# A change to a kernel

A Trainium2 kernel in raw Bass. Each change is traced through the code before it is run; then its result is given, and at the end why.

## The inputs

From the reference program:

~~~python
kernel_name = 'mk_hybrid_d1_jaxref_r8_5a811f'
~~~

The reference program's inputs, by name, type and shape:

~~~text
L0_attn_a_u: float32 [16, 256, 128]
L0_attn_a_w_in: float32 [128, 384]
L0_attn_a_b_in: float32 [384]
L0_attn_a_sf_w: float32 [384, 3]
L0_attn_a_sf_b: float32 [384]
L0_attn_a_f_w1: float32 [3, 64]
L0_attn_a_f_b1: float32 [64]
L0_attn_a_freq1: float32 [64]
L0_attn_a_f_w2: float32 [64, 64]
L0_attn_a_f_b2: float32 [64]
L0_attn_a_freq2: float32 [64]
L0_attn_a_f_w3: float32 [64, 64]
L0_attn_a_f_b3: float32 [64]
L0_attn_a_freq3: float32 [64]
L0_attn_a_f_wout: float32 [64, 128]
L0_attn_a_filt_bias: float32 [128]
L0_attn_a_w_out: float32 [128, 128]
L0_attn_a_b_out: float32 [128]
L0_attn_b_w_attn: float32 [128, 384]
L0_attn_b_w_proj: float32 [128, 128]
L0_ffn_gate_w: float32 [128, 8]
L0_ffn_sh_gate: float32 [128, 256]
L0_ffn_sh_up: float32 [128, 256]
L0_ffn_sh_down: float32 [256, 128]
L0_ffn_rt_gate: float32 [8, 128, 256]
L0_ffn_rt_up: float32 [8, 128, 256]
L0_ffn_rt_down: float32 [8, 256, 128]
~~~

## The kernel

This version passes the check below. Parts that the changes do not touch are left out, as marked.

~~~python
from contextlib import ExitStack
import numpy as np
import concourse.bass as bass
from concourse import mybir
F32 = mybir.dt.float32
BF16 = mybir.dt.bfloat16
I32 = mybir.dt.int32
U32 = mybir.dt.uint32
ALU = mybir.AluOpType
ACT = mybir.ActivationFunctionType
AX = mybir.AxisListType
P = 128
B, L, D = 16, 256, 128
TILES = B * L // P
PAIR = 4
PAIRS = TILES // PAIR
# ... lines 17 to 23 left out
E = 8
I = 256
IB = I // P
WE = 2 * I + IB * D
CONSTS = 8
RT = TILES + E - 1
RING = 6
BACK_PARTS = ((1, 7), (1,) * 8)
UP_BANKS = 4
WEIGHT_BUFS = 3
REGION = TILES * P
SORTED = -(-((E - 1) * REGION + RT * P) // (8 * P)) * 8 * P
BLANK_ROWS = 8
BLANK_N = BLANK_ROWS * (D + 1)
PE_TILES = PAIR * E
NORMED_BUFS = 3
LATER = PAIRS - 2
EARLY = 3
HEADS, HD = 16, 8
GROUPS = 4
IN_GROUP = HEADS // GROUPS
HC = 32
V_AT = HC - HD
V_N = HEADS * HC + V_AT
LN_EPS = 1e-5
ATT_EPS = 1e-6
NO_TOKEN = TILES * P
ROUND = 1.5 * 2.0 ** 23
TWO_PI_BELOW = 2 * 3.1415925
def packed(columns):
    at, where = 0, {}
    for name, n in columns:
# ... lines 56 to 67 left out
def shape_constants():
# ... lines 69 to 94 left out
    c["dump_numbers"] = NO_TOKEN + row + P * (np.arange(RT) % RING)[None] * 1.0
# ... lines 96 to 102 left out
def hybrid_block(nc, x, weights, filter_weights, f_w1, filt_bias, b_out, rt_gate, rt_up, rt_down,
                 tables, positions, out):
    with ExitStack() as ctx:
# ... lines 106 to 109 left out
        bank = [ctx.enter_context(nc.psum_tensor(f"bank{i}", [P, 512], F32)) for i in range(8)]
        sorted_rows = nc.dram_tensor("sorted_rows", [SORTED, D + 1], F32, kind="Internal").ap()
        routed = nc.dram_tensor("routed", [NO_TOKEN + RING * P, D], F32, kind="Internal").ap()
# ... lines 113 to 193 left out
        def norm_rstd(pool, ln, k):
            n = ln.n
            pool.wait_ge(ln.aggr, k + 1)
            pool.tensor_tensor(step_rstd[:, 0:n], step_stats[:, 0:n, 1], eps_tile[:, 0:n], ALU.add).then_inc(ln.rstd, 1)
# ... lines 198 to 207 left out
        def keep_stats(dve, m, first, n, added, count):
            at = m * TILES + first
            dve.wait_ge(added, count)
            wait(dve, e_aggr, at)
            for j in range(n):
                dve.bn_stats(stats_kept[:, j, :], residual[:, first + j, :]).then_inc(e_bn, 1)
            dve.wait_ge(e_bn, at + n)
            for j in range(n):
                dve.bn_aggr(mean_var[:, first + j, :], stats_kept[:, j, :]).then_inc(e_aggr, 1)
        def kept_rstd(pool, m, first, n):
            at = m * TILES + first
            here = rstd[:, first:first + n]
            pool.wait_ge(e_aggr, at + n)
            pool.tensor_tensor(here, mean_var[:, first:first + n, 1], eps_tile[:, 0:n], ALU.add).then_inc(e_eps, n)
# ... lines 222 to 298 left out
        dump = sb("dump", [P, RT])
        tile_expert = sb("tile_expert", [P, RT], I32)
        tile_base = sb("tile_base", [P, RT], I32)
        silu_sh = sb("silu_sh", [P, IB, PT])
        act_sh = prod[:].rearrange("p (r i) t -> p r i t", r=2)
        normed_of = (normed, *(conv_xv[:, c, :].rearrange("p (j d) -> p j d", j=PAIR) for c in range(2)))
        turn_banks = (bank[1], bank[1])
        logits_bank = (bank[2], bank[0])
        rank_bank = (bank[3], bank[4])
        silu_banks = ((bank[4], bank[6]), (bank[5], bank[7]))
        up_banks = ((bank[5], bank[0]), (bank[6], bank[2]))
        down_banks = (bank[7], bank[3])
        row_turn_banks = ((bank[1], bank[2]), (bank[0], bank[1]))
        row_up_banks = ((bank[3], bank[4], bank[0], bank[7]), (bank[4], bank[5], bank[2], bank[3]))
        row_down_banks = ((bank[5], bank[6]), (bank[6], bank[7]))
        def later(first, second, k, b):
            return (first if k == LATER else second)[b]
        def silu_bank(m, k, b):
            r, d = row_up_banks[m], row_down_banks[m]
            return later((r[3], r[0]), (r[2], d[0]), k, b) if k >= LATER else silu_banks[m][b]
        def up_bank(m, k, b):
            t, r, d = row_turn_banks[m], row_up_banks[m], row_down_banks[m]
            return later((t[0], r[1]), (d[1], r[3]), k, b) if k >= LATER else up_banks[m][b]
        def down_bank(m, k):
            if k >= LATER:
                return row_turn_banks[m][1] if k == LATER else row_up_banks[m][0]
            return down_banks[m]
        row_in = sb("row_in", [P, RING, D + 1])
        row_token = sb("row_token", [P, RING], I32)
        row_in_t = sb("row_in_t", [P, RING, P])
        row_silu = sb("row_silu", [P, RING, I])
        row_act = sb("row_act", [P, RING, I])
        row_weights = sb("row_weights", [P, WEIGHT_BUFS, 2 * I])
        row_out = sb("row_out", [P, RING, D])
        def normed_at(m, k):
            if m == 1 and k < 2:
                return row_silu[:].rearrange("p r i -> p (r i)")[:, k * PT:(k + 1) * PT]
            return wide[:, k * PT:(k + 1) * PT]
        early_shift = sb("early_shift", [P, EARLY * PAIR])
        e_shift = sem("e_shift")
        e_bn, e_aggr, e_eps, e_rstd = sem("e_bn"), sem("e_aggr"), sem("e_eps"), sem("e_rstd")
# ... lines 340 to 349 left out
        e_up, e_silu, e_act, e_down, e_added = (sem(f"e_{n}") for n in ("up", "silu", "act", "down", "added"))
        row_loaded = [sem(f"row_loaded{r}") for r in range(RING)]
# ... lines 352 to 354 left out
        row_stored = [sem(f"row_stored{r}") for r in range(RING)]
# ... lines 356 to 362 left out
        def routed_to(step, m, k):
            return len(ROUTE) * (PAIRS * m + k) + ROUTE.index(step) + 1
        def placed_to(step, m, k):
            return len(PLACED) * (PAIRS * m + k) + PLACED.index(step) + 1
        def tabled_to(step, m):
            return len(TILE_TABLE) * m + TILE_TABLE.index(step) + 1
        def slot(m, n):
            return (RT * m + n) % RING
        def uses(m, n):
            return (RT * m + n) // RING
        def slot_uses(m, r):
            return len([n for n in range(RT * (m + 1)) if n % RING == r])
        def pipelined(parts, n_items, ring=1, before=None, first=None):
            leads = [lead for lead, _ in parts]
            for n in range(-max(leads) if first is None else first, n_items - min(min(leads), 0)):
# ... lines 378 to 382 left out
        def beside(when, ring=1):
            def part(i, r):
                if i * ring + r in when:
                    when[i * ring + r]()
            return part
# ... lines 388 to 453 left out
        def results(m, first, n):
            if m == 0:
                return rows[:, first:first + n, 0:D]
            return scores_odd[:].rearrange("p (t d) -> p t d", t=TILES)[:, first:first + n, :]
        def part_of(m, pair):
            return sum(pair >= sum(BACK_PARTS[m][:n + 1]) for n in range(len(BACK_PARTS[m])))
        routed_v = routed[0:NO_TOKEN, :].rearrange("(p t) d -> p t d", p=P)
        def routed_io(sp, m):
            sp.wait_ge(e_tiles, tabled_to("tile_base", m))
            sp.wait_ge(e_sent, 16 * TILES * (m + 1))
            for n in range(RT):
                r, N = slot(m, n), RT * m + n
                base = sp.value_load(tile_base[0:1, n:n + 1], min_val=0, max_val=SORTED - P)
                wait(sp, row_turned, N - RING + 1)
                wait(sp, row_tokened, N - RING + 1)
                sp.dma_start(row_in[:, r, :], sorted_rows[bass.ds(base, P), :]).then_inc(row_loaded[r], 16)
            for r in range(RING):
                sp.wait_ge(row_stored[r], 16 * slot_uses(m, r))
            for k in range(PAIRS):
# ... lines 473 to 475 left out
        def _(sp):
# ... lines 477 to 492 left out
            for k in range(PAIRS):
                sp.wait_ge(e_summed, B + k + 1)
                sp.dma_start(out_v[:, k * PAIR:(k + 1) * PAIR, :], residual[:, k * PAIR:(k + 1) * PAIR, :]
                             ).then_inc(stored, 16)
            sp.wait_ge(stored, 16 * PAIRS)
# ... lines 498 to 500 left out
        def experts_pool(pool, m):
# ... lines 502 to 506 left out
                    pool.wait_ge(sorted_cleared, 16)
                    pool.wait_ge(tokens_numbered, 1)
                for j in range(PAIR):
                    t = k * PAIR + j
                    pool.wait_ge(e_rows, TILES * m + t + 1)
                    pool.indirect_dma_start(
                        sorted_rows, bass.IndirectOffsetOnAxis(ap=place[:, t:t + 1].bitcast(U32), axis=0),
                        rows[:, t, :], None).then_inc(e_sent, 16)
            def result_rows():
                for n in range(RT):
                    r, N = slot(m, n), RT * m + n
                    pool.wait_ge(row_copied_out, N + 1)
                    pool.wait_ge(row_tokened, N + 1)
                    pool.indirect_dma_start(
                        routed, bass.IndirectOffsetOnAxis(ap=row_token[:, r:r + 1].bitcast(U32), axis=0),
                        row_out[:, r, :], None).then_inc(row_stored[r], 16)
            return pair_rstd, send_rows, result_rows
        @block.gpsimd
        def _(pool):
            pool.memset(held[:, 15:16], 0.0).then_inc(const_made, 1)
            pool.memset(neg_half[:], -0.5).then_inc(const_made, 1)
            pool.memset(zeros, 0.0).then_inc(const_made, 1)
            pool.memset(ones_b[:], 1.0).then_inc(const_made, 1)
            pool.memset(eps_tile[:], LN_EPS).then_inc(const_made, 1)
            pool.memset(held[:, 13:14], 0.5).then_inc(const_made, 1)
            pool.wait_ge(const_made, CONSTS - 2)
            pool.affine_select(out=before_b[:], in_=ones_b[:], compare_op=ALU.is_gt, fill=0.0, base=0,
                               pattern=[[1, P]], channel_multiplier=-1).then_inc(const_made, 1)
            pool.memset(v_wide[:], 0.0).then_inc(const_made, 1)
            def norm_rstd_c(k):
                norm_rstd(pool, ln_c, k)
# ... lines 538 to 541 left out
            def spectrum_sums(k):
# ... lines 543 to 546 left out
                pool.tensor_tensor(spect_y[:, 1, :], prod[:, 2, :], prod[:, 3, :], ALU.add).then_inc(c_spect, 1)
# ... lines 548 to 551 left out
            def out_bias(k):
# ... lines 553 to 556 left out
                pool.tensor_tensor(here, here, b_out_all[:].rearrange("p (a d) -> p a d", a=1).to_broadcast(
                    [P, PAIR, D]), ALU.add).then_inc(c_bias, 1)
# ... lines 559 to 566 left out
            pipelined([(3, each(norm_rstd_c)), (2, each(out_bias)), (2, each(value)),
                       (1, each(spectrum_sums)), (-1, each(pair_rstd)), (-1, each(early_shifts)),
                       (0, beside({6: first_send, 7: second_send}))], PAIRS)
            for k in range(2, PAIRS):
                send_rows(k)
            result_rows()
            def att_rstd(i, r):
                norm_rstd(pool, ln_a, 2 * i + r)
            def att_qz(i, r):
                b = 2 * i + r
                pool.wait_ge(a_k_sum, b + 1)
                wait(pool, a_values, b - 1)
                pool.tensor_tensor(qz[:, r, :], qk(b)[:, 0:L], k_sum, ALU.mult).then_inc(a_qz, 1)
            def att_by_head(i, r):
                b = 2 * i + r
                pool.wait_ge(a_qk, b + 1)
                wait(pool, a_score, AT * GROUPS * (b - 1))
                for j in range(IN_GROUP):
                    pool.tensor_scalar(q_by_head[:, r, j, :], qk(b)[:, 0:L], head_in_group[:, j:j + 1], 1.0,
                                       ALU.mult, ALU.mult).then_inc(a_by_head, 1)
            def clear_future(t):
                def part(i, r):
                    b = 2 * i + r
                    for g in COPIED[t]:
                        n = place_in(COPIED, t, g)
                        pool.wait_ge(a_copied, N_COPIED * b + n + 1)
                        wait(pool, a_cleared, N_COPIED * (b - 1) + n + 1)
                        s = scores[r][:, t, g * IN_GROUP:(g + 1) * IN_GROUP, :]
                        pool.affine_select(out=s, in_=s, compare_op=ALU.is_ge, fill=0.0, base=0,
                                           pattern=[[0, IN_GROUP], [1, P]], channel_multiplier=-1).then_inc(a_cleared, 1)
                return part
            pair_rstd, send_rows, result_rows = experts_pool(pool, 1)
            def rstds(*pairs):
                def part():
                    for k in pairs:
# ... lines 602 to 608 left out
            pipelined([(2, att_qz), (3, att_by_head), (2, clear_future(0)), (5, att_rstd), (2, clear_future(1)),
                       (0, beside({10: rstds(0), 11: rstds(1), 12: rstds(2, 3), 13: rstds(4, 5), 14: first_send,
                                   15: second_send}, 2))], B, 2)
            pair_rstd(PAIRS - 1)
            for k in range(2, PAIRS):
# ... lines 614 to 617 left out
        def experts_pe(pe, m):
            def turn(k):
                K = PAIRS * m + k
                pe.wait_ge(e_normed, PAIR * (K + 1))
                wait(pe, e_copied, K)
                if k == 0 and m == 0:
                    pe.wait_ge(c_conv, 3 * PAIRS)
                if k == 0 and m == 1:
                    pe.wait_ge(a_relu, B)
# ... lines 627 to 629 left out
            def gate(k):
                K = PAIRS * m + k
# ... lines 632 to 634 left out
                if m == 1 and k < 3:
                    pe.wait_ge(a_v, B)
                    pe.wait_ge(a_recip_copied, B - 2 + k)
# ... lines 638 to 641 left out
            def rank(k):
                K = PAIRS * m + k
# ... lines 644 to 652 left out
                if k == PAIRS - 1:
# ... lines 654 to 657 left out
            def up_half(k, b):
                K = PAIRS * m + k
                pe.wait_ge(e_copied, K + 1)
                wait(pe, e_act, IB * (K - 1) + b + 1)
                if k == 0 and m == 0:
                    pe.wait_ge(*((c_prod, 4 * PAIRS) if b == 0 else (c_gated, PAIRS)))
                if k == 0 and m == 1 and b == 1:
                    pe.wait_ge(a_y, B)
# ... lines 666 to 668 left out
            def down(k):
                K = PAIRS * m + k
                wait(pe, e_added, K)
                if k == 0 and m == 0:
                    pe.wait_ge(c_added, PAIRS)
                if k == 0 and m == 1:
                    pe.wait_ge(a_added, B)
                for b in range(IB):
                    pe.wait_ge(e_act, IB * K + b + 1)
                    for j in range(PAIR):
                        last = mm(pe, down_bank(m, k)[:, j * P:(j + 1) * P], act_sh[:, K % 2, b, j * P:(j + 1) * P],
                                  shared_down[:, b, :], start=(b == 0 and j == 0), stop=(b == IB - 1),
                                  skip_group_check=True)
                last.then_inc(e_down, 1)
            def up(k):
                up_half(k, 0)
                up_half(k, 1)
            def pairs():
                gate(3)
                turn(4)
                down(0)
                rank(3)
                gate(4)
                up_half(1, 0)
                turn(5)
                up_half(1, 1)
                rank(4)
                gate(5)
                down(1)
                turn(6)
                up_half(2, 0)
                rank(5)
                gate(6)
                up_half(2, 1)
                turn(7)
                down(2)
                rank(6)
                gate(7)
                up(3)
                rank(7)
                down(3)
                for k in range(4, LATER):
                    up(k)
                    down(k)
            def row_turn(n):
# ... lines 714 to 716 left out
                pe.transpose(row_turn_banks[m][n % 2][:, 0:P], row_in[:, r, 0:D], ident).then_inc(row_turned, 1)
            def row_up_(n):
# ... lines 719 to 722 left out
                if n == UP_BANKS - 1:
                    pe.wait_ge(e_added, PAIRS * m + LATER)
                for b in range(2 * IB):
                    last = mm(pe, row_up_banks[m][n % UP_BANKS][:, b * P:(b + 1) * P],
# ... lines 727 to 733 left out
                for b in range(IB):
                    last = mm(pe, row_down_banks[m][n % 2][:, 0:D], row_act[:, r, b * P:(b + 1) * P],
                              experts[:, bass.ds(expert * WE + 2 * I + b * D, D)],
                              start=(b == 0), stop=(b == IB - 1))
                last.then_inc(row_down, 1)
            def row_tiles():
                pe.wait_ge(e_tiles, tabled_to("tile_expert", m))
                pipelined([(3, each(row_turn)), (2, each(row_up_)), (0, each(row_down_))], RT)
                pe.wait_ge(row_acted, RT * (m + 1))
                up(LATER)
                down(LATER)
                pe.wait_ge(row_copied_out, RT * (m + 1))
                up(LATER + 1)
                down(LATER + 1)
            return turn, gate, rank, up_half, pairs, row_tiles
        @block.tensor
        def _(pe):
            def half(h):
                return slice(h * ORDER, (h + 1) * ORDER)
            def filter_first():
                pe.wait_ge(filter_loaded, 48)
                for h in range(2):
                    last = mm(pe, bank[4][half(h), 0:HALF], f_w1_sb[:], positions_sb[:, h * HALF:(h + 1) * HALF])
                last.then_inc(flt_pe, 1)
            def filter_layer(n, w):
                pe.wait_ge(flt_act, n)
                for h in range(2):
                    last = mm(pe, bank[4][half(h), 0:HALF], w[half(h), :], filter_h[half(h), :])
                last.then_inc(flt_pe, 1)
# ... lines 763 to 791 left out
            def turn_value(k):
                pe.wait_ge(c_value, k + 1)
                pe.wait_ge(ln_c.copied, min(k + 2, PAIRS))
# ... lines 795 to 824 left out
                wait(pe, c_added, k)
                if k == 0:
                    pe.wait_ge(weights_loaded, 32)
                for j in range(PAIR):
                    last = mm(pe, bank[7][:, j * P:(j + 1) * P], gated[:, j * P:(j + 1) * P], w_out_sb)
                last.then_inc(c_out, 1)
            def conv_turn(k):
                wait(pe, c_value_copied, k - 1)
                if k == 0:
                    pe.wait_ge(ident_loaded, 16)
                norm_turn(pe, ln_c, k, bank[0])
            def tables_there():
                pe.wait_ge(const_made, CONSTS)
                pe.wait_ge(tables_loaded, 16)
            turn, gate, rank, up_half, pairs, row_tiles = experts_pe(pe, 0)
            def first_turn():
                turn(0)
            def first_gate():
                gate(0)
            def second_gate():
                gate(2)
            def second_turn():
                turn(1)
                rank(0)
            def first_shared():
                rank(1)
                up_half(0, 0)
                turn(3)
            def third_gate():
                gate(1)
            def third_turn():
                turn(2)
# ... lines 857 to 867 left out
            pipelined([(0, beside({6: first_turn})), (1, each(turn_value)), (2, each(project)),
                       (0, beside({6: first_gate, 7: second_gate})), (0, each(inverse)),
                       (0, beside({6: second_turn, 7: first_shared})), (1, each(forward)), (0, beside({6: third_gate})),
                       (3, each(conv_turn)), (0, each(project_out)), (0, beside({6: third_turn}))], PAIRS, 1,
                      {6: tables_there}, first=-1)
            rank(2)
            up_half(0, 1)
            pe.wait_ge(loaded_experts, 16 * len(expert_loads))
            pairs()
            row_tiles()
# ... lines 878 to 896 left out
                        if g in MASKED_BY_VECTOR[was_t]:
                            wait(pe, a_masked, N_MASKED * was_b + place_in(MASKED_BY_VECTOR, was_t, g) + 1)
                        else:
                            wait(pe, a_copied, N_COPIED * was_b + place_in(COPIED, was_t, g) + 1)
                        rows_g = slice(HC * g, HC * (g + 1))
                        mm(pe, bank[4 + g][:].rearrange("p (j q) -> p j q", j=IN_GROUP),
                           qk(b)[rows_g, L + t * P:L + (t + 1) * P], q_by_head[rows_g, r, :, t * P:(t + 1) * P]
                           ).then_inc(a_score, 1)
                return part
            def att_turn_keys(i, r):
                b = 2 * i + r
                wait(pe, a_added, b - 1)
                wait(pe, a_state, b)
                if b == 0:
                    pe.wait_ge(e_added, PAIRS)
                pe.transpose(bank[3][:, 3 * P:4 * P], qk(b)[:, L:L + P], ident).then_inc(a_k_turned, 1)
            def att_state(i, r):
                b = 2 * i + r
                pe.wait_ge(a_k_tok, b + 1)
                pe.wait_ge(a_v, b + 1)
                mm(pe, bank[3][:, 2 * P:3 * P].rearrange("p (h e) -> p h e", e=HD), k_tok[:],
                   v_wide[:, b % 3, 0, 0:HEADS * HC].rearrange("p (h c) -> p h c", c=HC)[:, :, V_AT:HC]
                   ).then_inc(a_state_mm, 1)
            def att_den(i, r):
                b = 2 * i + r
                pe.wait_ge(a_qz, b + 1)
                wait(pe, a_y, b)
                for t in range(AT):
                    last = mm(pe, bank[2][:, 2 * P + t * HEADS:2 * P + (t + 1) * HEADS], qz[:, r, t * P:(t + 1) * P],
                              head_of)
                last.then_inc(a_den_mm, 1)
            def att_values(i, r):
                b = 2 * i + r
                pe.wait_ge(a_masked, N_MASKED * (b + 1))
                pe.wait_ge(a_cleared, N_COPIED * (b + 1))
                pe.wait_ge(a_state, b + 1)
                mm(pe, bank[2][:, P:2 * P], state[:, r, :], qk(b)[:, P:2 * P], stop=False, skip_group_check=True)
                for t in (1, 0):
                    for j in range(IN_GROUP):
                        for g in range(GROUPS):
                            h = g * IN_GROUP + j
                            at = h * HC + V_AT - j * HD
                            last = mm(pe, bank[2][HC * g:HC * (g + 1), t * P:(t + 1) * P],
                                      v_wide[:, b % 3, t, at:at + HC], scores[r][:, t, h, :],
                                      start=False, stop=(j == IN_GROUP - 1), skip_group_check=True)
                last.then_inc(a_values, 1)
            def att_recip(i, r):
                b = 2 * i + r
                pe.wait_ge(a_wide, b + 1)
                pe.wait_ge(a_v, min(b + 3, B))
                if b >= B - 2:
                    pe.wait_ge(e_route, routed_to("is_top", 1, b - (B - 2)))
                for t in range(AT):
                    last = pe.transpose(bank[0][:, (2 + t) * P:(3 + t) * P], den_wide[:, t * P:(t + 1) * P], ident)
                last.then_inc(a_recip, 1)
            def att_out(i, r):
                b = 2 * i + r
                pe.wait_ge(a_y, b + 1)
                pe.wait_ge(a_state, min(b + 2, B))
                for t in range(AT):
                    last = mm(pe, bank[3][:, t * D:(t + 1) * D], att_yt[:, r, t * P:(t + 1) * P], w_proj_sb)
                last.then_inc(a_out, 1)
            turn, gate, rank, up_half, pairs, row_tiles = experts_pe(pe, 1)
            def turns(k):
                return lambda: turn(k)
            def gates_at(k):
                return lambda: gate(k)
            def opening():
                rank(0)
                up_half(0, 0)
                gate(2)
                turn(3)
                rank(1)
            def closing():
                up_half(0, 1)
                rank(2)
            pipelined([(2, att_scores(0)), (0, att_out), (1, att_recip), (4, att_turn), (1, att_values), (2, att_scores(1)),
                       (2, att_turn_keys), (0, beside({12: gates_at(0), 13: gates_at(1), 14: opening, 15: closing}, 2)),
                       (4, att_project), (2, att_state), (2, att_den),
                       (0, beside({11: turns(0), 12: turns(1), 13: turns(2)}, 2))], B, 2)
            pairs()
            row_tiles()
        def copy(act, out_, in_):
            return act.activation(out_, in_, ACT.Copy)
        def experts_act(act, m):
            def keep(k):
                K = PAIRS * m + k
                act.wait_ge(e_turned, K + 1)
                copy(act, normed_at(m, k), turn_banks[m][:]).then_inc(e_copied, 1)
            def scale_rows(k):
                K = PAIRS * m + k
                act.wait_ge(e_route, routed_to("top", m, k))
                act.activation(half_top[:, K % 2, :], top[:, K % 2, :], ACT.Tanh, scale=0.5).then_inc(e_score, 1)
                act.wait_ge(e_score, 2 * K + 1)
                act.activation(score[:, k * PAIR:(k + 1) * PAIR], half_top[:, K % 2, :], ACT.Identity,
                               bias=held[:, 13:14], scale=0.5).then_inc(e_score, 1)
# ... lines 993 to 997 left out
            def silu_half(k, b):
                K = PAIRS * m + k
# ... lines 1000 to 1008 left out
            def pairs():
# ... lines 1010 to 1025 left out
                for k in range(4, LATER):
                    shared_silu(k)
            def row_copy(n):
                r, N = slot(m, n), RT * m + n
                act.wait_ge(row_turned, N + 1)
                wait(act, row_up, N - RING + 1)
                copy(act, row_in_t[:, r, :], row_turn_banks[m][n % 2][:, 0:P]).then_inc(row_copied, 1)
            def row_silu_(n):
                r, N = slot(m, n), RT * m + n
                act.wait_ge(row_up, N + 1)
                wait(act, row_acted, N - RING + 1)
                act.activation(row_silu[:, r, :], row_up_banks[m][n % UP_BANKS][:, 0:I], ACT.Silu).then_inc(row_silued, 1)
            def row_result(n):
                r, N = slot(m, n), RT * m + n
                act.wait_ge(row_down, N + 1)
                wait(act, row_stored[r], 16 * uses(m, n))
                copy(act, row_out[:, r, :], row_down_banks[m][n % 2][:, 0:D]).then_inc(row_copied_out, 1)
            def row_tiles():
                pipelined([(3, each(row_copy)), (2, each(row_silu_)), (0, each(row_result))], RT)
                for k in range(LATER, PAIRS):
                    shared_silu(k)
            return silu_table, keep, scale_rows, silu_half, pairs, row_tiles
        @block.scalar
        def _(act):
# ... lines 1050 to 1096 left out
            silu_table, keep, scale_rows, silu_half, pairs, row_tiles = experts_act(act, 0)
            def early_apply(k):
                act.wait_ge(e_shift, 2 * k + 2)
                if k == 0:
                    act.wait_ge(ln_c.turned, PAIRS)
                else:
                    act.wait_ge(c_value, PAIRS)
# ... lines 1104 to 1130 left out
            pipelined([(0, beside({6: second_apply})), (1, each(copy_value)), (1, beside({0: copy_spectrum})),
                       (2, each(tap2)), (3, each(conv_apply)), (3, each(copy_normed)),
                       (0, beside({5: first_apply, 6: third_apply, 7: first_silu}))], PAIRS, 1, first=-1)
            silu_half(0, 1)
            pairs()
            row_tiles()
# ... lines 1137 to 1182 left out
            def att_recip_copy(i, r):
                b = 2 * i + r
                act.wait_ge(a_recip, b + 1)
                act.wait_ge(ln_a.turned, min(b + 4, B))
                wait(act, a_y, b)
                copy(act, recip, bank[0][:, L:2 * L]).then_inc(a_recip_copied, 1)
            silu_table, keep, scale_rows, silu_half, pairs, row_tiles = experts_act(act, 1)
# ... lines 1190 to 1200 left out
            pipelined([(1, att_wide), (4, att_apply), (2, att_scores_copy(0)), (1, att_recip_copy),
                       (0, beside({12: keeps(0), 13: keeps(1), 14: opening, 15: closing}, 2)), (4, att_normed),
                       (2, att_scores_copy(1)), (2, att_k), (4, att_features), (4, att_v),
                       (0, beside({13: first_scale}, 2))], B, 2, {13: silu_table})
            pairs()
            row_tiles()
        def experts_dve(dve, m):
# ... lines 1208 to 1212 left out
            def apply_kept(k):
                K = PAIRS * m + k
# ... lines 1215 to 1230 left out
            def choose(k):
                K = PAIRS * m + k
# ... lines 1233 to 1247 left out
                dve.tensor_reduce(chosen[:, then, 0, :], chosen[:, now, :, :].rearrange("p t e -> p e t"), AX.X,
                                  ALU.add).then_inc(e_route, 1)
            def find_place(k):
                K = PAIRS * m + k
                dve.wait_ge(e_ranked, K + 1)
                rank = rank_bank[m][:, 0:PE_TILES].rearrange("p (t e) -> p t e", e=E)
                placed_step("place_of", k, dve.tensor_tensor(r_a[:], rank, chosen[:, K % 2, 1:PAIR + 1, :], ALU.mult))
                placed_step("place_f", k, dve.tensor_reduce(place_f[:], r_a[:], AX.X, ALU.add))
# ... lines 1256 to 1259 left out
            def tile_experts():
# ... lines 1261 to 1263 left out
                tabled_step("tiles_x", dve.tensor_scalar(n_tiles[:], n_tok[:], (P - 1) / 2, 1.0 / P, ALU.add, ALU.mult))
                tabled_step("tiles_round", dve.tensor_scalar(n_tiles[:], n_tiles[:], ROUND, None, ALU.add))
                tabled_step("n_tiles", dve.tensor_scalar(n_tiles[:], n_tiles[:], ROUND, None, ALU.subtract))
                tabled_step("tile_ends", dve.tensor_tensor_scan(tile_ends[:], n_tiles[:], zeros[:, 0:E], 0.0, ALU.add,
                                                                ALU.add))
                tabled_step("past", dve.tensor_tensor(cmp_e[:], bc(tile_ends[:, 0:steps], 1, RT),
                                                      bc(tile_numbers, 2, steps), ALU.is_le))
                tabled_step("expert_f", dve.tensor_reduce(tile_f[:], cmp_e[:], AX.X, ALU.add))
                tabled_step("tile_expert", dve.tensor_copy(tile_expert[:], tile_f[:]))
            def tile_bases():
                steps = E - 1
                tabled_step("base_step", dve.tensor_scalar(base_step[:], n_tiles[:], -float(P), float(REGION), ALU.mult,
                                                           ALU.add))
                tabled_step("base_of", dve.tensor_tensor(cmp_step[:], cmp_e[:], bc(base_step[:, 0:steps], 1, RT),
                                                         ALU.mult))
                tabled_step("base_f", dve.tensor_reduce(tile_f[:], cmp_step[:], AX.X, ALU.add))
                tabled_step("base", dve.tensor_tensor(tile_f[:], tile_f[:], tile_starts, ALU.add))
                tabled_step("tile_base", dve.tensor_copy(tile_base[:], tile_f[:]))
            def blank_table():
# ... lines 1283 to 1285 left out
                tabled_step("left_tiles", dve.scalar_tensor_tensor(left_step[:, 0:steps], n_tiles[:, 0:steps], float(P),
                                                                   left_step[:, 0:steps], ALU.mult, ALU.add))
                tabled_step("left_of", dve.tensor_tensor(cmp_step[:], cmp_e[:], bc(left_step[:, 0:steps], 1, RT),
                                                         ALU.mult))
                tabled_step("left_f", dve.tensor_reduce(left[:], cmp_step[:], AX.X, ALU.add))
# ... lines 1291 to 1294 left out
            def gate_up(k, b):
                K = PAIRS * m + k
                dve.wait_ge(e_silu, IB * K + b + 1)
                wait(dve, e_down, K - 1)
                dve.tensor_tensor(act_sh[:, K % 2, b, :], silu_sh[:, b, :], up_bank(m, k, b)[:], ALU.mult
                                  ).then_inc(e_act, 1)
            def add_shared(k):
                dve.wait_ge(e_down, PAIRS * m + k + 1)
                here = residual[:, k * PAIR:(k + 1) * PAIR, :]
                dve.tensor_tensor(here, here, down_bank(m, k)[:].rearrange("p (j d) -> p j d", j=PAIR), ALU.add
                                  ).then_inc(e_added, 1)
            def pairs():
                choose(3)
                gate_up(0, 1)
# ... lines 1309 to 1312 left out
                add_shared(0)
                gate_up(1, 0)
                gate_up(1, 1)
# ... lines 1316 to 1318 left out
                add_shared(1)
                gate_up(2, 0)
                find_place(5)
                choose(6)
                gate_up(2, 1)
                find_place(6)
                choose(7)
                add_shared(2)
                gate_up(3, 0)
                find_place(7)
                gate_up(3, 1)
                tile_experts()
                tile_bases()
                gate_up(4, 0)
                add_shared(3)
                gate_up(4, 1)
                row_expert(0)
                gate_up(5, 0)
                add_shared(4)
                gate_up(5, 1)
                row_expert(1)
                row_expert(2)
                blank_table()
                add_shared(5)
            def row_gate_up(n):
                r, N = slot(m, n), RT * m + n
                dve.wait_ge(row_silued, N + 1)
                wait(dve, row_down, N - RING + 1)
                dve.tensor_tensor(row_act[:, r, :], row_silu[:, r, :], row_up_banks[m][n % UP_BANKS][:, I:2 * I], ALU.mult
                                  ).then_inc(row_acted, 1)
            def row_expert(n):
                N = RT * m + n
                e = dve.value_load(tile_expert[0:1, n:n + 1], min_val=0, max_val=E - 1)
                wait(dve, row_up, N - WEIGHT_BUFS + 1)
                dve.tensor_scalar(row_weights[:, N % WEIGHT_BUFS, :], experts[:, bass.ds(e * WE, 2 * I)], 1.0, None,
                                  ALU.mult).then_inc(row_weighted, 1)
            def row_numbers(n):
                r = slot(m, n)
                dve.wait_ge(row_loaded[r], 16 * (uses(m, n) + 1))
                wait(dve, row_stored[r], 16 * uses(m, n))
                dve.tensor_tensor(row_token[:, r:r + 1], row_in[:, r, D:D + 1], dump[:, n:n + 1], ALU.max
                                  ).then_inc(row_tokened, 1)
            def row_tiles():
                pipelined([(3, lambda i, r: row_expert(i) if i >= WEIGHT_BUFS else None), (2, each(row_gate_up)),
                           (2, each(row_numbers))], RT)
                gate_up(LATER, 0)
                gate_up(LATER, 1)
                add_shared(LATER)
                gate_up(LATER + 1, 0)
            return apply_kept, choose, find_place, gate_up, add_shared, pairs, row_tiles
        def add_routed(dve, m, first, n):
            part = part_of(m, first // PAIR)
            dve.wait_ge(e_back[m][part], 16 * BACK_PARTS[m][part])
            here = residual[:, first:first + n, :]
            dve.wait_ge(e_added, PAIRS * m + first // PAIR + 1)
            dve.tensor_tensor(here, here, results(m, first, n), ALU.add).then_inc(e_summed, 1)
        @block.vector
        def _(dve):
# ... lines 1377 to 1385 left out
            def filter_layer(n):
                dve.wait_ge(flt_pe, n + 1)
                flt_step(dve.tensor_scalar(filter_a[:], bank[4][:, 0:HALF], f_vec[:, 2 * n:2 * n + 1],
                                           filter_turns[:, n:n + 1], ALU.add, ALU.mult))
                wait(dve, flt_act, n)
                flt_step(dve.tensor_scalar(filter_r[:], filter_a[:], ROUND, None, ALU.add))
# ... lines 1392 to 1394 left out
            def short_conv_edges():
# ... lines 1396 to 1401 left out
                edge_step(dve.tensor_tensor(conv_edge[:, :, 0], taps[:, :, 0], taps[:, :, 1], ALU.add))
                edge_step(dve.tensor_tensor(conv_bias[:], conv_edge[:, :, 0], taps[:, :, 2], ALU.add))
                edge_step(dve.tensor_tensor(conv_bias[:], conv_bias[:], b_in_sb, ALU.mult))
                edge_step(dve.tensor_tensor(conv_bias[:], conv_bias[:], sf_b_sb, ALU.add))
# ... lines 1406 to 1424 left out
            def short_conv(k):
                def seqs(ap):
                    return ap.rearrange("p (b t) -> p b t", b=2)
                for n, g in enumerate(THIRDS):
# ... lines 1429 to 1431 left out
                    dve.tensor_tensor(dst[:, :, 0:2], dst[:, :, 0:2],
                                      conv_edge[:, g, :].unsqueeze(1).to_broadcast([P, 2, 2]), ALU.add
                                      ).then_inc(c_edge, 1)
                    dve.wait_ge(c_edge, 3 * k + n + 1)
                    dve.scalar_tensor_tensor(dst[:, :, 1:L], src[:, :, 0:L - 1], taps[:, g, 1:2], dst[:, :, 1:L],
                                             ALU.mult, ALU.add).then_inc(c_tap1, 1)
                    dve.wait_ge(c_tap1, 3 * k + n + 1)
                    dve.scalar_tensor_tensor(dst[:, :, 2:L], src[:, :, 0:L - 2], taps[:, g, 0:1], dst[:, :, 2:L],
                                             ALU.mult, ALU.add).then_inc(c_conv, 1)
# ... lines 1441 to 1448 left out
            def gate(k):
# ... lines 1450 to 1452 left out
            def add_conv(k):
# ... lines 1454 to 1456 left out
                dve.tensor_tensor(here, here, bank[7][:].rearrange("p (j d) -> p j d", j=PAIR), ALU.add
# ... lines 1458 to 1467 left out
            apply_kept, choose, find_place, gate_up, add_shared, pairs, row_tiles = experts_dve(dve, 0)
# ... lines 1469 to 1477 left out
            def second_place():
                find_place(1)
                gate_up(0, 0)
# ... lines 1481 to 1489 left out
            pipelined([(3, each(conv_stats_in)), (2, each(short_conv)), (0, beside({6: first_choice, 7: third_choice})),
                       (0, each(gate)), (0, beside({6: first_place, 7: second_place})),
                       (1, beside({0: first_frequency})), (1, each(products)), (0, beside({6: second_choice})),
                       (0, each(add_conv)), (0, each(conv_stats))], PAIRS, 1, {6: tables_there}, first=-1)
            apply_kept(4)
            find_place(2)
            pairs()
            row_tiles()
            def att_in(i, r):
                b = 2 * i + r
                add_routed(dve, 0, b * AT, AT)
# ... lines 1501 to 1506 left out
            def att_feature_sum(i, r):
# ... lines 1508 to 1510 left out
                dve.scalar_tensor_tensor(qk(b), att_exp, 1.0, att_relu, ALU.min, ALU.add).then_inc(a_qk, 1)
            def att_k_sum(i, r):
# ... lines 1513 to 1515 left out
                dve.tensor_tensor_scan(k_sum, qk(b)[:, L:2 * L], zeros[:, 0:L], 0.0, ALU.add, ALU.add).then_inc(a_k_sum, 1)
# ... lines 1517 to 1532 left out
            def att_den(i, r):
# ... lines 1534 to 1536 left out
                dve.tensor_scalar(den[:], bank[2][:, 2 * P:2 * P + AT * HEADS], ATT_EPS, None, ALU.add
# ... lines 1538 to 1542 left out
                dve.wait_ge(a_values, b + 1)
                dve.wait_ge(a_recip_copied, b + 1)
                wait(dve, a_out, b - 1)
                dve.tensor_tensor(att_yt[:, r, :], bank[2][:, 0:L], recip, ALU.mult).then_inc(a_y, 1)
            def att_add(i, r):
                b = 2 * i + r
                dve.wait_ge(a_out, b + 1)
                here = residual[:, bass.ds(b * AT, AT), :]
                dve.tensor_tensor(here, here, bank[3][:, 0:AT * D].rearrange("p (t d) -> p t d", t=AT), ALU.add
                                  ).then_inc(a_added, 1)
            def att_stats(i, r):
                keep_stats(dve, 1, (2 * i + r) * AT, AT, a_added, 2 * i + r + 1)
            last_gate_up, last_add = gate_up, add_shared
            def later_gate_up():
                last_gate_up(LATER + 1, 1)
            def later_add():
                last_add(LATER + 1)
            apply_kept, choose, find_place, gate_up, add_shared, pairs, row_tiles = experts_dve(dve, 1)
            def first_apply():
                dve.wait_ge(ln_a.turned, B)
                apply_kept(0)
            def first_choice():
                apply_kept(1)
                choose(0)
            def second_choice():
                choose(1)
                apply_kept(2)
            def third_apply():
                apply_kept(3)
            def third_choice():
                find_place(0)
                gate_up(0, 0)
                choose(2)
                find_place(1)
            def third_place():
                find_place(2)
                apply_kept(4)
            pipelined([(1, att_den), (1, att_state), (4, att_shift), (3, att_feature_sum), (2, att_mask(0)), (0, att_add),
                       (5, att_in), (0, att_stats), (3, att_k_sum), (0, beside({14: third_apply}, 2)), (1, att_divide),
                       (2, att_mask(1)), (0, beside({11: first_apply, 12: first_choice, 13: second_choice,
                                                     14: third_choice, 15: third_place}, 2))],
                      B, 2, {-4: later_gate_up, -3: later_add})
            pairs()
            row_tiles()
            add_routed(dve, 1, 0, PAIR)
            gate_up(LATER + 1, 1)
            add_routed(dve, 1, PAIR, PAIR)
            add_shared(LATER + 1)
            for k in range(2, PAIRS):
                add_routed(dve, 1, k * PAIR, PAIR)
THIRDS = (1, 2, 0)
EDGE_STEPS = 7
FLT_LAYER = 3
FLT_LAYERS = 3 * FLT_LAYER + 1
FLT_SPECTRUM = FLT_LAYERS + 2 + 2
FLT_COPIED = 6
def kernel(L0_attn_a_u, L0_attn_a_w_in, L0_attn_a_b_in, L0_attn_a_sf_w, L0_attn_a_sf_b, L0_attn_a_f_w1,
           L0_attn_a_f_b1, L0_attn_a_freq1, L0_attn_a_f_w2, L0_attn_a_f_b2, L0_attn_a_freq2, L0_attn_a_f_w3,
           L0_attn_a_f_b3, L0_attn_a_freq3, L0_attn_a_f_wout, L0_attn_a_filt_bias, L0_attn_a_w_out,
           L0_attn_a_b_out, L0_attn_b_w_attn, L0_attn_b_w_proj, L0_ffn_gate_w, L0_ffn_sh_gate, L0_ffn_sh_up,
           L0_ffn_sh_down, L0_ffn_rt_gate, L0_ffn_rt_up, L0_ffn_rt_down):
    import concourse.bacc as bacc
    from concourse.bass_utils import run_bass_kernel_spmd
# ... lines 1606 to 1628 left out
    out = nc.dram_tensor("out", (B, L, D), F32, kind="ExternalOutput").ap()
    hybrid_block(nc, *args, out)
    return run_bass_kernel_spmd(nc, [arrays], core_ids=[0]).results[0]["out"]
~~~

## The check

Each version is built for the chip and then run in the instruction-level simulator with its race detector on. The run must end, and the outputs must be finite and agree with the reference within bounds. A version can fail by a data race, a semaphore race, a deadlock, NaN or inf, wrong values, a read of memory that it has not written, or a refusal by the build. The simulator fills memory that was never written with NaN and refuses most reads of bytes that still belong to an earlier tile.

## Change 1, to the kernel above

~~~diff
--- before.py
+++ after.py
@@ -519,7 +519,7 @@
                     pool.wait_ge(row_tokened, N + 1)
                     pool.indirect_dma_start(
                         routed, bass.IndirectOffsetOnAxis(ap=row_token[:, r:r + 1].bitcast(U32), axis=0),
-                        row_out[:, r, :], None).then_inc(row_stored[r], 16)
+                        row_out[:, r, :], None, bounds_check=NO_TOKEN + RING * P - 1, oob_is_err=False, compute_op=ALU.add).then_inc(row_stored[r], 16)
             return pair_rstd, send_rows, result_rows
         @block.gpsimd
         def _(pool):
~~~

### Trace

1. The diff has one hunk, in `result_rows` of `experts_pool`. The scatter from `row_out[:, r, :]` into DRAM `routed` gains three arguments: `bounds_check=NO_TOKEN + RING * P - 1`, `oob_is_err=False` and `compute_op=ALU.add`. Touched: `routed`, `row_out`, `row_token`, `row_stored[r]`. The helper runs for m = 0 and m = 1. Waits, increments and shapes stay.

2. Numbers. `TILES` = 16*256/128 = 32, `RT` = 39, `RING` = 6, `NO_TOKEN` = 4096. `routed` has 4096 + 768 = 4864 rows of 128 fp32, so the bound is 4863, its last row. The largest dump number is 4096 + 127 + 128*5 = 4863. Is any needed row dropped by the bound? Tokens stay below 4096 and dump rows end at 4863, so the bound excludes nothing.

3. Is the operand legal? The Trainium skill's DMA page gives accumulate during DMA to the GpSimd (SWDGE) path only, and this DMA is issued by `pool`. Source and destination are both `F32`, SBUF to DRAM, with no PSUM. Legality raises no objection here.

4. Slot reuse, by hand. For m = 0, n = 0: r = 0, waits `row_copied_out >= 1` and `row_tokened >= 1`. For n = 6: r = 0, `uses` = 1, so `row_numbers` and `row_result` wait for `row_stored[0] >= 16` before rewriting `row_token` and `row_out`. For n = 38: r = 2, uses = 6, wait 96. For m = 1, n = 0: N = 39, r = 3, `uses` = 6, wait 96, which is the number of m = 0 uses of slot 3 (3, 9, 15, 21, 27, 33). The increment is still 16 per DMA, so all these counts keep their meaning.

5. Can two accumulates hit the same row while in flight? The same page warns that an accumulate reads its destination and writes later with nothing holding the bytes. Dump rows repeat with `np.arange(RT) % RING`, so n and n + 6 share them, and those also share a slot. The step 4 wait on `row_stored[r]` puts the second after the first's completion. Within one DMA, the `row` term makes the dump numbers distinct per partition. The single `chosen` expert per token sends a token to one sorted row, so each real row occurs once per m. Across layers, `sp.wait_ge(row_stored[r], 16 * slot_uses(m, r))` drains m = 0 before its results are read back. No overlap is found.

6. What does the add read on its first trip? Before, the scatter replaced each row, so the old bytes did not matter. Now row q becomes old `routed[q]` plus `row_out`. `routed` is declared as `nc.dram_tensor("routed", [NO_TOKEN + RING * P, D], F32, kind="Internal")`, so no input fills it. The printed writes to it are this scatter alone. The Pool wait `pool.wait_ge(sorted_cleared, 16)` is in `send_rows`, ahead of writes to `sorted_rows`, a different tensor; `result_rows` has no wait for any clear of `routed`. Lines 113 to 193 and others are left out; the printed lines show no clear.

7. Follow the values. Never-written memory holds NaN in the simulator. At m = 0, n = 0, the old row is NaN, and NaN + `row_out` = NaN, for every token row on its first hit. `routed_io` then brings back `routed_v`, rows 0 to 4095, after the `row_stored` waits. `add_routed(dve, 0, ...)` adds `results(0, ...)` into `residual`, which goes through attention and finally to `out_v`. Every one of the 4096 tokens is affected.

8. Would layer two be right if `routed` began at zero? No: at m = 1 each row still holds layer 0's expert result, so `routed` would become layer 0 plus layer 1, and `add_routed(dve, 1, ...)` would add the earlier result again. That would be finite but wrong. It lies behind step 7's fault.

9. Ranking. Bounds, operand rules, slots and ordering hold. The certain fault is the accumulate onto an unwritten destination, met at the first m = 0 scatter on any schedule. As NaN fill is what that read returns, the forecast is NaN on the way to the output; a report worded as an unwritten read is the nearest alternative, and stale layer-0 sums come third.

Verdict before the run: it produces NaN or inf (chance of passing: 3 in 100).

### Result

The version produced NaN or inf.

~~~text
NonfiniteError: routed has 65536 nan elements, 100%
~~~

## Trying a fix

Steps 6 to 8 found it: `compute_op=ALU.add` reads never-written `routed`. The message's 65536 elements equal `P * PAIR * D`, likely one pair's read-back in `routed_io`. A repair that keeps `compute_op=ALU.add` on this buffer must zero `routed` before each layer's scatters, after layer 0's read-back; Pool's `result_rows` orders both.

~~~diff
--- before.py
+++ after.py
@@ -337,4 +337,5 @@
         early_shift = sb("early_shift", [P, EARLY * PAIR])
         e_shift = sem("e_shift")
+        routed_cleared = sem("routed_cleared")
         e_bn, e_aggr, e_eps, e_rstd = sem("e_bn"), sem("e_aggr"), sem("e_eps"), sem("e_rstd")
         e_normed, e_turned, e_copied = sem("e_normed"), sem("e_turned"), sem("e_copied")
@@ -514,4 +515,12 @@
                         rows[:, t, :], None).then_inc(e_sent, 16)
             def result_rows():
+                if m == 1:
+                    for part, n_back in enumerate(BACK_PARTS[0]):
+                        pool.wait_ge(e_back[0][part], 16 * n_back)
+                clears = (NO_TOKEN + RING * P) // (2 * P)
+                for c in range(clears):
+                    pool.dma_start(routed[c * 2 * P:(c + 1) * 2 * P, :].rearrange("(p t) d -> p (t d)", p=P),
+                                   zeros[:, 0:2 * D]).then_inc(routed_cleared, 16)
+                pool.wait_ge(routed_cleared, 16 * clears * (m + 1))
                 for n in range(RT):
                     r, N = slot(m, n), RT * m + n
~~~

Nineteen DMAs of 256 rows cover all 4864 rows, dump rows included, and Pool waits for 304 or 608 before scattering. Layer 1 clears only after both `e_back[0]` counts, 16 and 112, so no layer 0 sum survives. Remaining risks are left-out lines: the dtype and lifetime of `zeros`, the number of semaphores, and how the read-back increments `e_back`. A pass is likely. Chance of passing: 83 in 100.

The patched version passed the check.

The run confirms that zeroing `routed` before each layer's scatters removes the NaN and keeps the bound and the accumulate; the patched version was not run on a chip. It cures the fault. Neither the layer 1 clear nor its `e_back` waits were tested alone. The zeroing is needed only while `compute_op=ALU.add` stays; taking that argument out again would also remove the fault. That the message names a read-back rests on left-out lines.

## Why change 1 failed

The Trainium skill's DMA page gives the deciding rule: an accumulating DMA reads its destination and writes it later. Before the change the scatter replaced each row, so neither the fill at m = 0 nor layer 0's result at m = 1 could reach `residual`, and no clear was needed.

A chip would be harmed as well (not run). Nothing printed zeroes `routed` before m = 0, and at m = 1 `add_routed(dve, 1, ...)` would add layer 0's result a second time.

The trace in hindsight. Step 6 decided it and step 7 followed the NaN to the read-back. Slot counts (96 at n = 38 and at N = 39), the top index 4863 and `RT` = 39 all recount. Step 9's "met at the first m = 0 scatter" places where the NaN arises; one scatter covers 128*128 = 16384 elements, fewer than reported, so the report likely came at the read of a pair, as step 7's route implies. The result settles the doubt over an unseen clear in the left-out lines: none reached those rows. Step 5's "single `chosen` expert per token" rests on left-out lines. Step 8's stale layer-0 sum was not run by itself; the patched version prevents it by clearing `routed` again after layer 0's read-back.

To carry over. When a DMA into a buffer changes from a plain write to an accumulate, check who initialises the destination before the first use and who clears it before each reuse that must not keep the earlier sum, such as the second layer here.
